# A change to a kernel

A Trainium2 kernel in Tile for eight cores. Each change is traced through the code before it is run; then its result is given, and at the end why.

## The inputs

From the reference program:

~~~python
kernel_name = 'mk_vit_tower_d1_tok_img256_94b556'
~~~

The reference program's inputs, by name, type and shape, before any split over the cores:

~~~text
x: bfloat16 [8, 3, 512, 512]
L0_tok_Wp: bfloat16 [768, 256]
L0_tok_bp: bfloat16 [256]
L0_tok_W1: bfloat16 [2, 256]
L0_tok_b1: bfloat16 [256]
L0_tok_W2: bfloat16 [256, 256]
L0_tok_b2: bfloat16 [256]
L0_attn_ln_gamma: bfloat16 [256]
L0_attn_ln_beta: bfloat16 [256]
L0_attn_W_qkv: bfloat16 [768, 256]
L0_attn_W_gate: bfloat16 [256, 256]
L0_attn_b_gate: bfloat16 [256]
L0_attn_W_final: bfloat16 [256, 256]
L0_attn_b_final: bfloat16 [256]
L0_ffn_W1: bfloat16 [256, 1024]
L0_ffn_b1: bfloat16 [1024]
L0_ffn_Wg: bfloat16 [1024, 8]
L0_ffn_bg: bfloat16 [8]
L0_ffn_Wd: bfloat16 [8, 1024, 256]
L0_ffn_bd: bfloat16 [8, 256]
~~~

## The kernel

This version passes the check below.

~~~python
import concourse.bass as bass
import concourse.tile as tile
from concourse import mybir
from concourse.masks import make_identity
from concourse.kernels.custom_comms.operand import get_peer_info
from concourse.libnrt import PhysicalAddress, logical_to_physical_core_id
AF = mybir.ActivationFunctionType
ALU = mybir.AluOpType
AX = mybir.AxisListType
ET = mybir.EngineType
BF = mybir.dt.bfloat16
F32 = mybir.dt.float32
F16 = mybir.dt.float16
I32 = mybir.dt.int32
U16 = mybir.dt.uint16
PSUM = bass.MemoryType.PSUM
EPS = 1e-5
L_LO, L_HI = 1e-20, 1e30
def phys(arm, r):
    base = arm.logical - arm.logical % 8
    return PhysicalAddress.from_phys(logical_to_physical_core_id(base + r, arm.node_id_4), node_id=arm.node_id_4)
def HTs16(t):
    return t[:].bitcast(F16).rearrange("p a (t r) -> p a t r", r=2)
def input_shard_spec():
    return {"x": (("core_a", "core_b", "hbm"), None, None, None)}
def kernel(tc, ins, outs):
    nc = tc.nc
    out = outs[0]
    const = tc.alloc_tile_pool(name="const", bufs=1)
    V, S, G, PE = nc.vector, nc.scalar, nc.gpsimd, nc.tensor
    S.preload_act_table_set("natural_log_exp_and_others")
    mid = tc.alloc_tile_pool(name="mid", bufs=1)
    xpool = tc.alloc_tile_pool(name="xpool", bufs=1)
    wps = xpool.tile([128, 8, 256], BF, name="wps")
    wsrc = ins["L0_tok_Wp"].rearrange("(c py m s) d -> s (c py) m d", c=3, py=16, m=8, s=2)
    xs = xpool.tile([128, 32, 512], BF, name="xs")
    xin = ins["x"]
    on16 = const.tile([128, 128], F16, name="on16")
    V.memset(on16[:], 1.0)
    wz = xpool.tile([128, 512], F16, name="wz")
    V.memset(wz[:], 0.0)
    V.memset(wps[96:128].rearrange("p a b -> p (a b)").bitcast(F32), 0.0)
    xsz = xs[96:128].rearrange("p a b -> p (a b)").bitcast(F32)
    V.memset(xsz[:, 0:2048], 0.0)
    V.memset(xsz[:, 2048:4096], 0.0)
    def load_x(ch, s, eng):
        for c in range(3):
            p0 = s * 48 + c * 16
            src = xin[0, c].rearrange("(i py) w -> py i w", py=16)[:, ch * 8:(ch + 1) * 8, s:512]
            eng.dma_start(out=xs[p0:p0 + 16, ch * 8:(ch + 1) * 8, 0:512 - s], in_=src)
    vrow1 = const.tile([6, 128], BF, name="vrow1")
    vrows = const.tile([14, 128], BF, name="vrows")
    r = 0
    cols = {}
    for nm, src, n in [("w1", ins["L0_tok_W1"], 4), ("b1", ins["L0_tok_b1"], 2),
                       ("gam", ins["L0_attn_ln_gamma"], 2), ("bet", ins["L0_attn_ln_beta"], 2),
                       ("bg", ins["L0_attn_b_gate"], 2), ("fb1", ins["L0_ffn_b1"], 8)]:
        src = src.rearrange("k (c p) -> (k c) p", p=128) if len(src.shape) > 1 else src.rearrange("(c p) -> c p", p=128)
        if nm in ("w1", "b1"):
            nc.scalar.dma_start(out=vrow1[r:r + n, :], in_=src)
        else:
            G.dma_start(out=vrows[r - 6:r - 6 + n, :], in_=src)
        cols[nm] = r
        r += n
    nc.sync.dma_start(out=wps[0:48], in_=wsrc[0])
    nc.scalar.dma_start(out=wps[48:96], in_=wsrc[1])
    load_x(0, 0, nc.sync)
    load_x(0, 1, nc.scalar)
    w2 = xpool.tile([128, 2, 256], BF, name="w2")
    nc.sync.dma_start(out=w2[:], in_=ins["L0_tok_W2"].rearrange("(a p) c -> p a c", p=128))
    load_x(1, 0, nc.sync)
    load_x(1, 1, nc.sync)
    wqkv = xpool.tile([128, 8, 256], BF, name="wqkv")
    nc.sync.dma_start(out=wqkv[:, 0:6, :], in_=ins["L0_attn_W_qkv"].rearrange("(a p) c -> p a c", p=128))
    nc.sync.dma_start(out=wqkv[:, 6:8, :], in_=ins["L0_attn_W_gate"].rearrange("(a p) c -> p a c", p=128))
    for ch in range(2, 4):
        load_x(ch, 0, nc.sync)
        load_x(ch, 1, nc.sync)
    ident = const.tile([128, 128], BF, name="ident")
    make_identity(nc, ident[:])
    gidx = const.tile([128, 32], F32, name="gidx")
    G.iota(gidx[:], pattern=[[1, 32]], base=0, channel_multiplier=0, allow_small_or_imprecise_dtypes=True)
    rows = const.tile([2, 256], BF, name="rows")
    G.dma_start(out=rows[0:1, :], in_=ins["L0_tok_bp"].rearrange("(o d) -> o d", o=1))
    G.dma_start(out=rows[1:2, :], in_=ins["L0_tok_b2"].rearrange("(o d) -> o d", o=1))
    G.memset(xsz[:, 4096:8192], 0.0)
    bfin = const.tile([1, 256], BF, name="bfin")
    wfn = const.tile([128, 2, 256], BF, name="wfn")
    ffw1 = const.tile([128, 2, 1024], BF, name="ffw1")
    ffwg = const.tile([128, 8, 8], BF, name="ffwg")
    ffbg = const.tile([1, 8], BF, name="ffbg")
    ffbd = const.tile([8, 256], BF, name="ffbd")
    ffwd = const.tile([128, 8, 8, 256], BF, name="ffwd")
    def load_late():
        nc.sync.dma_start(out=wfn[:], in_=ins["L0_attn_W_final"].rearrange("(a p) c -> p a c", p=128))
        nc.sync.dma_start(out=bfin[:], in_=ins["L0_attn_b_final"].rearrange("(o d) -> o d", o=1))
        nc.sync.dma_start(out=ffw1[:], in_=ins["L0_ffn_W1"].rearrange("(a p) c -> p a c", p=128))
        nc.sync.dma_start(out=ffwg[:], in_=ins["L0_ffn_Wg"].rearrange("(a p) c -> p a c", p=128))
        nc.sync.dma_start(out=ffbg[:], in_=ins["L0_ffn_bg"].rearrange("(o d) -> o d", o=1))
        nc.sync.dma_start(out=ffbd[:], in_=ins["L0_ffn_bd"][:, :])
        wdsrc = ins["L0_ffn_Wd"].rearrange("e (k p) d -> p e k d", p=128)
        for k in range(4):
            nc.sync.dma_start(out=ffwd[:, 2 * k:2 * k + 2], in_=wdsrc[:, 2 * k:2 * k + 2])
    id16 = const.tile([128, 128], F16, name="id16")
    V.tensor_copy(id16[:], ident[:])
    ones = const.tile([2, 128], BF, name="ones")
    V.memset(ones[:], 1.0)
    onec = const.tile([128, 1], F32, name="onec")
    V.memset(onec[:], 1.0)
    eps1 = const.tile([128, 2], F32, name="eps1")
    V.memset(eps1[:, 0:1], EPS)
    V.memset(eps1[:, 1:2], EPS * EPS)
    hh = const.tile([128, 8, 256], F32, name="hh")
    n1s = const.tile([128, 8, 256], F16, name="n1s")
    R = const.tile([128, 8, 256], F32, name="R")
    qT = const.tile([128, 2, 1024], F16, name="qT")
    qz = mid.tile([128, 4, 2, 1024], F16, name="qz")
    kT = const.tile([128, 2, 1024], F16, name="kT")
    gT = const.tile([128, 2, 1024], F16, name="gT")
    vv = const.tile([128, 8, 256], F16, name="vv")
    aT = const.tile([128, 2, 1024], F16, name="aT")
    wfT = const.tile([128, 2, 256], BF, name="wfT")
    pv = const.tile([128, 20], F32, name="pv")
    hbg = const.tile([128, 2], F32, name="hbg")
    Lall = const.tile([128, 2, 8, 4], F32, name="Lall")
    nrm = mid.tile([128, 2, 1024], F16, name="nrm")
    n1T = mid.tile([128, 2, 1024], F16, name="n1T")
    wT = mid.tile([128, 2, 1024], BF, name="wT")
    hid = xpool.tile([128, 2, 1024], F16, name="hid")
    psO = tc.alloc_tile_pool(name="psO", bufs=1, space=PSUM)
    man = tc.manual_schedule(engines={ET.PE, ET.Activation})
    man.__enter__()
    accQ = psO.tile([128, 1024], F32, name="acc")
    qslot = [0]
    def qbank():
        qslot[0] ^= 1
        return accQ[:, qslot[0] * 512:qslot[0] * 512 + 512]
    def do_k(ch, gs, eng, pq=None):
        pq = qbank() if pq is None else pq
        cs = slice(ch * 256, ch * 256 + 256)
        for g in gs:
            for c in range(2):
                PE.matmul(pq[:, g * 256:(g + 1) * 256], lhsT=wT[:, c, 256 + g * 128:384 + g * 128], rhs=nrm[:, c, cs],
                          start=(c == 0), stop=(c == 1))
        src = pq[:, gs[0] * 256:(gs[-1] + 1) * 256].rearrange("p (g t) -> p g t", t=256)
        (S.copy if eng is S else V.tensor_copy)(kT[:, gs[0]:gs[-1] + 1, cs], src)
    def do_q(ch, eng):
        pq = qbank()
        cs = slice(ch * 256, ch * 256 + 256)
        for g in range(2):
            for c in range(2):
                PE.matmul(pq[:, g * 256:(g + 1) * 256], lhsT=wT[:, c, g * 128:128 + g * 128], rhs=nrm[:, c, cs],
                          start=(c == 0), stop=(c == 1))
        src = pq.rearrange("p (g t) -> p g t", t=256)
        if eng is S:
            S.mul(qT[:, :, cs], src, 32 ** -0.5)
        else:
            V.tensor_scalar(out=qT[:, :, cs], in0=src, scalar1=32 ** -0.5, scalar2=None, op0=ALU.mult)
    def pad_q(ch, eng):
        cs = slice(ch * 256, ch * 256 + 256)
        for h in range(4):
            hp = slice(32 * h, 32 * h + 32)
            eng.tensor_copy(qz[hp, h, :, cs], qT[hp, :, cs])
    def do_v(ch, eng):
        pq = qbank()
        for u in range(2):
            T = 2 * ch + u
            for c in range(2):
                PE.matmul(pq[:, u * 256:(u + 1) * 256], lhsT=nrm[:, c, T * 128:(T + 1) * 128], rhs=wT[:, c, 512:768],
                          start=(c == 0), stop=(c == 1))
        (S.copy if eng is S else V.tensor_copy)(vv[:, 2 * ch:2 * ch + 2, :], pq.rearrange("p (u d) -> p u d", u=2))
    def do_n1t(half):
        pq = qbank().bitcast(F16)
        for t4 in range(4):
            for c in range(2):
                PE.transpose(pq[:, c * 512 + t4 * 128:c * 512 + (t4 + 1) * 128], n1s[:, half * 4 + t4, c * 128:(c + 1) * 128], id16[:])
        V.tensor_copy(n1T[:, :, half * 512:half * 512 + 512], pq.rearrange("p (c t) -> p c t", c=2))
    def do_gate(half, g):
        pq = qbank()
        hs = slice(half * 512, half * 512 + 512)
        for c in range(2):
            PE.matmul(pq, lhsT=wT[:, c, 768 + g * 128:768 + (g + 1) * 128], rhs=n1T[:, c, hs], start=(c == 0), stop=(c == 1))
        S.activation(out=gT[:, g, hs], in_=pq, func=AF.Tanh, scale=0.5, bias=hbg[:, g:g + 1])
    def do_wf():
        pq = qbank().bitcast(BF)
        for c in range(2):
            for a in range(2):
                PE.transpose(pq[:, c * 256 + a * 128:c * 256 + (a + 1) * 128], wfn[:, a, c * 128:(c + 1) * 128], ident[:])
        V.tensor_scalar(out=wfT[:].rearrange("p a b -> p (a b)"), in0=pq[:, 0:512], scalar1=0.5, scalar2=None, op0=ALU.mult)
    with tc.tile_pool(name="psT", bufs=2, space=PSUM) as psT, \
         tc.tile_pool(name="psE", bufs=4, space=PSUM) as psE, \
         tc.tile_pool(name="wk", bufs=3) as wk:
        def warm(n, w=512):
            for _ in range(n):
                PE.matmul(qbank()[:, 0:w], lhsT=on16[:], rhs=wz[:, 0:w], start=True, stop=True)
        wzf = wz[:].bitcast(F32)
        for h in range(4):
            S.activation(out=qz[:, h].rearrange("p g t -> p (g t)").bitcast(F32).rearrange("p (a b) -> p a b", b=256),
                         in_=wzf.unsqueeze(1).to_broadcast([128, 4, 256]), func=AF.Copy)
        warm(7)
        pt = psT.tile([128, 1024], BF, name="pt")
        PE.transpose(pt[:, 0:6], vrow1[:, :], ident[0:6, 0:6])
        V.tensor_copy(pv[:, 0:6], pt[:, 0:6])
        V.tensor_scalar(out=gidx[:], in0=gidx[:], scalar1=1.0 / 31.0, scalar2=None, op0=ALU.mult)
        for c in range(2):
            pa = wk.tile([128, 32], F32, name="pa")
            pb = wk.tile([128, 32], F32, name="pb")
            V.tensor_scalar(out=pa[:], in0=gidx[:], scalar1=pv[:, cols["w1"] + c:cols["w1"] + c + 1],
                            scalar2=pv[:, cols["b1"] + c:cols["b1"] + c + 1], op0=ALU.mult, op1=ALU.add)
            V.tensor_scalar(out=pb[:], in0=gidx[:], scalar1=pv[:, cols["w1"] + 2 + c:cols["w1"] + 3 + c],
                            scalar2=None, op0=ALU.mult)
            tmp = wk.tile([128, 32, 32], F32, name="postmp")
            V.tensor_tensor(out=tmp[:], in0=pa[:].unsqueeze(2).to_broadcast([128, 32, 32]),
                            in1=pb[:].unsqueeze(1).to_broadcast([128, 32, 32]), op=ALU.add)
            V.tensor_scalar(out=hid[:, c, :], in0=tmp[:].rearrange("p a b -> p (a b)"), scalar1=0.0, scalar2=None, op0=ALU.max)
        pes, mvs, rss = {}, {}, {}
        def patch(ch):
            pes[ch] = psE.tile([128, 2, 256], F32, name="pe")
            for u in range(2):
                T = 2 * ch + u
                for m in range(8):
                    lhsT = xs[:, T * 4:(T + 1) * 4, :].rearrange("p i (j x) -> p (i j) x", x=16)[:, :, 2 * m]
                    PE.matmul(pes[ch][:, u, :], lhsT=lhsT, rhs=wps[:, m, :], start=(u == 0 and m == 0), stop=False)
        def pos(ch):
            for u in range(2):
                T = 2 * ch + u
                for c in range(2):
                    PE.matmul(pes[ch][:, u, :], lhsT=hid[:, c, T * 128:(T + 1) * 128], rhs=w2[:, c, :], start=False, stop=False)
                PE.matmul(pes[ch][:, u, :], lhsT=ones[0:2, 0:128], rhs=rows[0:2, :], start=False, stop=(u == 1))
        def norms(ch, fill=None):
            mv = wk.tile([128, 2, 2], F32, name="mv")
            for u in range(2):
                T = 2 * ch + u
                st = wk.tile([128, 6], F32, name="st")
                V.bn_stats(st[:], pes[ch][:, u, :])
                V.bn_aggr(mv[:, u, :], st[:])
            S.copy(hh[:, 2 * ch:2 * ch + 2, :], pes[ch][:])
            if fill:
                fill()
            ln = wk.tile([128, 2, 2], F32, name="ln")
            S.activation(out=ln[:, 1, :], in_=mv[:, :, 1], func=AF.Ln, scale=1.0 + EPS, bias=eps1[:, 1:2])
            S.activation(out=ln[:, 0, :], in_=mv[:, :, 1], func=AF.Ln, scale=1.0, bias=eps1[:, 0:1])
            rs = wk.tile([128, 2, 2], F32, name="rs")
            S.activation(out=rs[:], in_=ln[:], func=AF.Exp, scale=-0.5)
            mvs[ch], rss[ch] = mv, rs
            for u in range(2):
                T = 2 * ch + u
                G.tensor_scalar(out=n1s[:, T, :], in0=hh[:, T, :], scalar1=mv[:, u, 0:1], scalar2=rs[:, 0, u:u + 1], op0=ALU.subtract, op1=ALU.mult)
        def trans(ch):
            ptn = psT.tile([128, 1024], F16, name="pt")
            for u in range(2):
                T = 2 * ch + u
                n12 = wk.tile([128, 256], F16, name="n12")
                V.tensor_scalar(out=n12[:], in0=hh[:, T, :], scalar1=mvs[ch][:, u, 0:1], scalar2=rss[ch][:, 1, u:u + 1], op0=ALU.subtract, op1=ALU.mult)
                for c in range(2):
                    PE.transpose(ptn[:, c * 256 + u * 128:c * 256 + (u + 1) * 128], n12[:, c * 128:(c + 1) * 128], id16[:])
            for c in range(2):
                V.tensor_scalar(out=nrm[:, c, ch * 256:(ch + 1) * 256], in0=ptn[:, c * 256:(c + 1) * 256],
                                scalar1=pv[:, cols["gam"] + c:cols["gam"] + c + 1],
                                scalar2=pv[:, cols["bet"] + c:cols["bet"] + c + 1], op0=ALU.mult, op1=ALU.add)
        warm(6)
        patch(0)
        pt = psT.tile([128, 1024], BF, name="pt")
        PE.transpose(pt[:, 32:46], vrows[:, :], ident[0:14, 0:14])
        V.tensor_copy(pv[:, 6:20], pt[:, 32:46])
        V.tensor_scalar(out=hbg[:], in0=pv[:, cols["bg"]:cols["bg"] + 2], scalar1=0.5, scalar2=None, op0=ALU.mult)
        patch(1)
        pos(0)
        norms(0)
        pos(1)
        norms(1)
        patch(2)
        pos(2)
        norms(2)
        trans(0)
        patch(3)
        pos(3)
        pw = []
        for c in range(2):
            pw.append(psT.tile([128, 1024], BF, name="pt"))
            for a in range(8):
                PE.transpose(pw[c][:, a * 128:(a + 1) * 128], wqkv[:, a, c * 128:(c + 1) * 128], ident[:])
        norms(3, lambda: S.copy(wT[:, 0, 0:512], pw[0][:, 0:512]))
        S.copy(wT[:, 1, 0:512], pw[1][:, 0:512])
        for c in range(2):
            V.tensor_copy(wT[:, c, 512:1024], pw[c][:, 512:1024])
        warm(2)
        trans(1)
        pk = lambda: psE.tile([128, 2, 256], F32, name="pe")[:].rearrange("p a b -> p (a b)")
        do_k(0, (0, 1), S, pk())
        do_q(0, S)
        warm(2)
        trans(2)
        do_k(1, (0, 1), S, pk())
        warm(2)
        do_k(2, (0, 1), S, pk())
        S.preload_act_table_set("exp_and_others")
        warm(2)
        trans(3)
        do_k(3, (0,), S, pk())
        pad_q(0, V)
        warm(2)
    xpool.release()
    load_late()
    kw = dict(allow_small_or_imprecise_dtypes=True)
    w8 = const.tile([128, 8], F32, name="w8")
    G.iota(w8[:], pattern=[[-1, 8]], base=8, channel_multiplier=0, **kw)
    m128 = const.tile([128, 8], F32, name="m128")
    G.iota(m128[:], pattern=[[128, 8]], base=0, channel_multiplier=0, **kw)
    tokv = const.tile([128, 8], F32, name="tokv")
    G.iota(tokv[:], pattern=[[128, 8]], base=-1024, channel_multiplier=1, **kw)
    pcol = const.tile([128, 1], F32, name="pcol")
    G.iota(pcol[:], pattern=[[0, 1]], base=0, channel_multiplier=1, **kw)
    s15 = const.tile([1, 15], F32, name="s15")
    G.iota(s15[:], pattern=[[1, 15]], base=0, channel_multiplier=0, **kw)
    iq = const.tile([128, 128], F16, name="iq")
    G.iota(iq[:], pattern=[[0, 8], [1, 16]], base=0, channel_multiplier=0, **kw)
    i16 = const.tile([128, 120], F16, name="i16")
    G.iota(i16[:], pattern=[[1, 120]], base=0, channel_multiplier=0, **kw)
    su = const.tile([128, 128], F16, name="su")
    G.iota(su[:], pattern=[[1, 128]], base=0, channel_multiplier=0, **kw)
    V.tensor_scalar(out=su[:], in0=su[:], scalar1=pcol[:, 0:1], scalar2=None, op0=ALU.is_gt)
    M1 = const.tile([128, 9, 8], F16, name="M1")
    V.memset(M1[:], 0.0)
    man.__exit__(None, None, None)
    man = tc.manual_schedule(engines={ET.PE, ET.Activation, ET.DVE})
    man.__enter__()
    psS = tc.alloc_tile_pool(name="psS", bufs=3, space=PSUM, reuse_waits="tile")
    with tc.tile_pool(name="ep", bufs=24) as ep, \
         tc.tile_pool(name="ej", bufs=2) as ej, \
         tc.tile_pool(name="sm", bufs=4) as sm:
        Es, accs, vss = {}, {}, {}
        window = {0: lambda: (do_q(1, V), pad_q(1, G)), 1: lambda: do_v(0, V), 13: lambda: do_v(1, V), 14: lambda: do_k(3, (1,), V), 2: lambda: (do_q(2, V), pad_q(2, G)), 3: lambda: (do_q(3, V), pad_q(3, G)),
                  4: lambda: do_v(2, V), 5: lambda: do_v(3, V), 6: lambda: do_n1t(0), 7: lambda: do_gate(0, 0),
                  8: lambda: do_gate(0, 1), 9: lambda: do_n1t(1), 10: lambda: do_gate(1, 0), 11: lambda: do_gate(1, 1),
                  12: do_wf}
        def pv_mm(u):
            gi, j = u // 2, u % 2
            g, it = gi // 8, gi % 8
            if it == 0 and j == 0:
                accs[g] = psO.tile([128, 1024], F32, name="acc")
            if j == 0:
                rL = sm.tile([128, 4], F32, name="rL")
                V.reciprocal(rL[:], Lall[:, g, it, :])
                vs = sm.tile([128, 4, 32], BF, name="vs")
                V.tensor_tensor(out=vs[:], in0=vv[:, it, g * 128:(g + 1) * 128].rearrange("p (h d) -> p h d", h=4),
                                in1=rL[:].unsqueeze(2).to_broadcast([128, 4, 32]), op=ALU.mult)
                vss[(g, it)] = vs
            for h in range(4):
                PE.matmul(accs[g][32 * h:32 * h + 32, j * 512:(j + 1) * 512], lhsT=vss[(g, it)][:, h, :],
                          rhs=Es[(g, it, h)][:, j * 512:(j + 1) * 512], start=(it == 0), stop=(it == 7))
            if it == 7:
                js = slice(j * 512, j * 512 + 512)
                V.scalar_tensor_tensor(out=aT[:, g, js], in0=gT[:, g, js], scalar=1.0, in1=accs[g][:, js], op0=ALU.add, op1=ALU.mult)
        def row_sum(n):
            junk = ej.tile([128, 1024], BF, name="junk")
            V.tensor_scalar(out=junk[:], in0=Es[(n // 32, (n // 4) % 8, n % 4)][:], scalar1=1.0, scalar2=None, op0=ALU.mult, op1=ALU.add,
                            accum_out=Lall[:, n // 32, (n // 4) % 8, n % 4:n % 4 + 1])
        u, sn, dve = 0, 0, 0.0
        for n in range(64):
            g, it, h = n // 32, (n // 4) % 8, n % 4
            hp = slice(32 * h, 32 * h + 32)
            sp = psS.tile([128, 1024], F32, name="sp")
            for j in range(2):
                PE.matmul(sp[:, j * 512:(j + 1) * 512], lhsT=qz[:, h, g, it * 128:(it + 1) * 128],
                          rhs=kT[:, g, j * 512:(j + 1) * 512], start=True, stop=True)
            E = ep.tile([128, 1024], BF, name="E")
            if n < 62:
                S.activation(out=E[:], in_=sp[:], func=AF.Exp)
            else:
                S.activation(out=E[:], in_=sp[:], func=AF.Exp, accum_out=Lall[:, g, it, h:h + 1])
            Es[(g, it, h)] = E
            if n in window:
                window[n]()
                dve += 0.65
            while sn <= n - 3 and dve + 0.65 <= (n + 1) * 0.9:
                row_sum(sn)
                sn += 1
                dve += 0.65
            dve = max(dve, (n - 1) * 0.9)
            q = u // 2
            if n >= 16 and sn > 4 * q + 3 and n >= 4 * q + 8 and (n % 4 < 2 or q < (n - 12) // 4):
                pv_mm(u)
                u += 1
            if n >= 16 and n % 2 == 0 and n // 2 - 8 < 8:
                T = n // 2 - 8
                G.tensor_tensor(out=R[:, T, :], in0=hh[:, T, :], in1=n1s[:, T, :], op=ALU.add)
        while sn < 62:
            row_sum(sn)
            sn += 1
        S.preload_act_table_set("natural_log_exp_and_others")
        Lf = Lall[:].rearrange("p a b c -> p (a b c)")
        flag = const.tile([1, 1], I32, name="flag")
        cl = sm.tile([128, 64], F32, name="cl")
        V.tensor_scalar(out=cl[:], in0=Lf, scalar1=L_LO, scalar2=L_HI, op0=ALU.max, op1=ALU.min)
        V.tensor_tensor(out=cl[:], in0=cl[:], in1=Lf, op=ALU.not_equal)
        while u < 32:
            pv_mm(u)
            u += 1
        pf = psS.tile([128, 1024], F32, name="sp")
        PE.matmul(pf[0:1, 0:64], lhsT=onec[:], rhs=cl[:], start=True, stop=True)
        V.tensor_reduce(out=flag[:], in_=pf[0:1, 0:64], axis=AX.X, op=ALU.max)
    man.__exit__(None, None, None)
    psS.release()
    psO.release()
    mid.release()
    fv = nc.values_load(flag[0:1, 0:1], min_val=0, max_val=128)
    with tc.If(fv > 0):
        with tc.tile_pool(name="fps", bufs=1, space=PSUM) as fps, tc.tile_pool(name="fb", bufs=1) as fb:
            for g in range(2):
                zz = fb.tile([128, 512], BF, name="zz")
                V.memset(zz[:], 0.0)
                acc = fps.tile([128, 1024], F32, name="facc")
                for j in range(2):
                    PE.matmul(acc[:, j * 512:(j + 1) * 512], lhsT=zz[:, 0:128], rhs=zz[:], start=True, stop=True)
                oacc = fb.tile([128, 1024], F32, name="oacc")
                V.tensor_copy(oacc[:], acc[:])
                with tc.For_i(0, 8) as it:
                    qs = fb.tile([128, 128], F16, name="qs")
                    V.tensor_copy(qs[:], qT[:, g, bass.ds(it * 128, 128)])
                    vsl = fb.tile([128, 128], F16, name="vsl")
                    V.tensor_copy(vsl[:], vv[:, bass.ds(it, 1), g * 128:(g + 1) * 128].rearrange("p o c -> p (o c)"))
                    fL = fb.tile([128, 4], F32, name="fL")
                    fm = fb.tile([128, 4], F32, name="fm")
                    fvs = fb.tile([128, 4, 32], BF, name="fvs")
                    fo = fps.tile([128, 1024], F32, name="fo")
                    for h in range(4):
                        hp = slice(32 * h, 32 * h + 32)
                        sp = fps.tile([128, 1024], F32, name="fsp")
                        for j in range(2):
                            PE.matmul(sp[:, j * 512:(j + 1) * 512], lhsT=qs[hp, :],
                                      rhs=kT[hp, g, j * 512:(j + 1) * 512], start=True, stop=True)
                        V.tensor_reduce(out=fm[:, h:h + 1], in_=sp[:], axis=AX.X, op=ALU.max, negate=True)
                        E = fb.tile([128, 1024], BF, name="fE")
                        S.activation(out=E[:], in_=sp[:], func=AF.Exp, bias=fm[:, h:h + 1], scale=1.0, accum_out=fL[:, h:h + 1])
                        V.reciprocal(fL[:, h:h + 1], fL[:, h:h + 1])
                        V.tensor_scalar(out=fvs[:, h, :], in0=vsl[:, hp], scalar1=fL[:, h:h + 1], scalar2=None, op0=ALU.mult)
                        for j in range(2):
                            PE.matmul(fo[hp, j * 512:(j + 1) * 512], lhsT=fvs[:, h, :], rhs=E[:, j * 512:(j + 1) * 512],
                                      start=True, stop=True)
                    V.tensor_tensor(out=oacc[:], in0=oacc[:], in1=fo[:], op=ALU.add)
                V.scalar_tensor_tensor(out=aT[:, g, :], in0=gT[:, g, :], scalar=1.0, in1=oacc[:], op0=ALU.add, op1=ALU.mult)
    post = tc.alloc_tile_pool(name="post", bufs=1)
    H2 = post.tile([128, 8, 256], F32, name="H2")
    n2T = post.tile([128, 2, 1024], F16, name="n2T")
    HT = post.tile([128, 4, 1024], F32, name="HT")
    with tc.tile_pool(name="psA", bufs=2, space=PSUM, reuse_waits="tile") as psA, \
         tc.tile_pool(name="psB", bufs=2, space=PSUM, reuse_waits="tile") as psB, \
         tc.tile_pool(name="psC", bufs=2, space=PSUM, reuse_waits="tile") as psC, \
         tc.tile_pool(name="psL", bufs=1, space=PSUM, reuse_waits="tile") as psL, \
         tc.tile_pool(name="wk2", bufs=3) as wk:
        lg = psL.tile([128, 8, 8], F32, name="lg")
        with tc.manual_schedule(engines={ET.Activation}):
            for half in range(2):
                ptn = psB.tile([128, 1024], F16, name="ptn")
                mv = wk.tile([128, 4, 2], F32, name="mv2")
                for t4 in range(4):
                    T = half * 4 + t4
                    pa = psA.tile([128, 256], F32, name="pa")
                    PE.matmul(pa[:], lhsT=ones[0:1, 0:128], rhs=bfin[0:1, :], start=True, stop=False)
                    for g in range(2):
                        PE.matmul(pa[:], lhsT=aT[:, g, T * 128:(T + 1) * 128], rhs=wfT[:, g, :], start=False, stop=(g == 1))
                    V.tensor_tensor(out=H2[:, T, :], in0=pa[:], in1=R[:, T, :], op=ALU.add)
                    st = wk.tile([128, 6], F32, name="st2")
                    V.bn_stats(st[:], H2[:, T, :])
                    V.bn_aggr(mv[:, t4, :], st[:])
                ln = wk.tile([128, 4], F32, name="ln2")
                S.activation(out=ln[:], in_=mv[:, :, 1], func=AF.Ln, scale=1.0, bias=eps1[:, 0:1])
                rs = wk.tile([128, 4], F32, name="rs2")
                S.activation(out=rs[:], in_=ln[:], func=AF.Exp, scale=-0.5)
                for t4 in range(4):
                    T = half * 4 + t4
                    n2 = wk.tile([128, 256], F16, name="n2")
                    V.tensor_scalar(out=n2[:], in0=H2[:, T, :], scalar1=mv[:, t4, 0:1], scalar2=rs[:, t4:t4 + 1], op0=ALU.subtract, op1=ALU.mult)
                    for c in range(2):
                        PE.transpose(ptn[:, c * 512 + t4 * 128:c * 512 + (t4 + 1) * 128], n2[:, c * 128:(c + 1) * 128], id16[:])
                hs = slice(half * 512, half * 512 + 512)
                V.tensor_copy(n2T[:, :, hs], ptn[:].rearrange("p (c t) -> p c t", c=2))
            for half in range(2):
                hs = slice(half * 512, half * 512 + 512)
                for k in range(8):
                    ph = psC.tile([128, 512], F32, name="ph")
                    for c in range(2):
                        PE.matmul(ph[:], lhsT=ffw1[:, c, k * 128:(k + 1) * 128], rhs=n2T[:, c, hs], start=(c == 0), stop=(c == 1))
                    S.activation(out=HTs16(HT)[:, k // 2, hs, k % 2], in_=ph[:], func=AF.Gelu, bias=pv[:, cols["fb1"] + k:cols["fb1"] + k + 1], scale=1.0)
                for t4 in range(4):
                    T = half * 4 + t4
                    for k in range(8):
                        PE.matmul(lg[:, T, :], lhsT=HTs16(HT)[:, k // 2, T * 128:(T + 1) * 128, k % 2], rhs=ffwg[:, k, :], start=(k == 0), stop=False)
                    PE.matmul(lg[:, T, :], lhsT=ones[0:1, 0:128], rhs=ffbg[0:1, :], start=False, stop=True)
        ob = post.tile([128, 8, 256], BF, name="ob")
        def warm(n, w=512):
            for _ in range(n):
                wm = psC.tile([128, 512], F32, name="ph")
                PE.matmul(wm[:, 0:w], lhsT=on16[:], rhs=n2T[:, 0, 0:w], start=True, stop=True)
        with tc.manual_schedule(engines={ET.PE}):
            mx = wk.tile([128, 8], F32, name="mx")
            V.tensor_reduce(out=mx[:], in_=lg[:], axis=AX.X, op=ALU.max)
            dl = wk.tile([128, 8, 8], F32, name="dl")
            V.tensor_tensor(out=dl[:], in0=lg[:], in1=mx[:].unsqueeze(2).to_broadcast([128, 8, 8]), op=ALU.subtract)
            cc = wk.tile([128, 8, 8], F32, name="cc")
            V.scalar_tensor_tensor(out=cc[:], in0=dl[:], scalar=0.0, in1=w8[:].unsqueeze(1).to_broadcast([128, 8, 8]),
                                   op0=ALU.is_equal, op1=ALU.mult)
            cm = wk.tile([128, 8], F32, name="cm")
            V.tensor_reduce(out=cm[:], in_=cc[:], axis=AX.X, op=ALU.max)
            V.tensor_tensor(out=M1[:, 0:8, :], in0=cc[:], in1=cm[:].unsqueeze(2).to_broadcast([128, 8, 8]), op=ALU.is_equal)
            ex = wk.tile([128, 8, 8], F32, name="ex")
            S.activation(out=ex[:], in_=dl[:], func=AF.Exp)
            warm(3)
            rx = psL.tile([128, 192], F32, name="rx")
            rk = rx[:, 0:72].rearrange("p (t e) -> p t e", e=8)
            PE.matmul(rk, lhsT=su[:], rhs=M1[:], start=True, stop=False)
            for T in range(8):
                PE.matmul(rk[:, T + 1:9, :], lhsT=on16[:], rhs=M1[:, T:T + 1, :].to_broadcast([128, 8 - T, 8]),
                          start=False, stop=(T == 7))
            warm(8)
            cnt = wk.tile([128, 8], F32, name="cnt")
            V.tensor_copy(cnt[:], rk[:, 8, :])
            gt = wk.tile([128, 8, 8], F32, name="gt")
            V.tensor_tensor(out=gt[:], in0=cnt[:].unsqueeze(2).to_broadcast([128, 8, 8]),
                            in1=m128[:].unsqueeze(1).to_broadcast([128, 8, 8]), op=ALU.is_gt)
            tl = wk.tile([128, 8], F32, name="tl")
            V.tensor_reduce(out=tl[:], in_=gt[:], axis=AX.X, op=ALU.add)
            en = wk.tile([128, 8], F32, name="en")
            V.tensor_tensor_scan(out=en[:], data0=tl[:], data1=tl[:], initial=0.0, op0=ALU.add, op1=ALU.bypass)
            sb = wk.tile([128, 8], F32, name="sb")
            V.tensor_tensor(out=sb[:], in0=en[:], in1=tl[:], op=ALU.subtract)
            V.tensor_scalar(out=sb[:], in0=sb[:], scalar1=128.0, scalar2=None, op0=ALU.mult)
            t1 = wk.tile([128, 8, 8], F32, name="t1")
            V.tensor_tensor(out=t1[:], in0=rk[:, 0:8, :], in1=sb[:].unsqueeze(1).to_broadcast([128, 8, 8]), op=ALU.add)
            V.tensor_tensor(out=t1[:], in0=t1[:], in1=M1[:, 0:8, :], op=ALU.mult)
            slot = wk.tile([128, 8], F32, name="slot")
            V.tensor_reduce(out=slot[:], in_=t1[:], axis=AX.X, op=ALU.add)
            hi = wk.tile([128, 8], F32, name="hi")
            V.tensor_scalar(out=hi[:], in0=slot[:], scalar1=-7.5, scalar2=0.0625, op0=ALU.add, op1=ALU.mult)
            V.tensor_scalar(out=hi[:], in0=hi[:], scalar1=12582912.0, scalar2=12582912.0, op0=ALU.add, op1=ALU.subtract)
            low = wk.tile([128, 8], F32, name="low")
            V.scalar_tensor_tensor(out=low[:], in0=hi[:], scalar=-16.0, in1=slot[:], op0=ALU.mult, op1=ALU.add)
            ce = wk.tile([1, 15, 8], F32, name="ce")
            V.tensor_tensor(out=ce[:], in0=en[0:1, :].unsqueeze(1).to_broadcast([1, 15, 8]),
                            in1=s15[:].unsqueeze(2).to_broadcast([1, 15, 8]), op=ALU.is_le)
            ef = wk.tile([1, 15], F32, name="ef")
            V.tensor_reduce(out=ef[:], in_=ce[:], axis=AX.X, op=ALU.add)
            ei = post.tile([1, 15], I32, name="ei")
            V.tensor_scalar(out=ei[:], in0=ef[:], scalar1=7.0, scalar2=None, op0=ALU.min)
            _, evs = nc.values_load_multi_w_load_instructions(
                ei[0:1, :], engines=[ET.PE], min_val=0, max_val=7,
                skip_runtime_bounds_check_because="a count of at most 8 experts clamped to 7 just above")
            LOW = post.tile([128, 8, 128], F16, name="LOW")
            SCV = post.tile([128, 8, 120], F16, name="SCV")
            ix = rx[:, 72:192]
            for T in range(8):
                V.tensor_scalar(out=LOW[:, T, :], in0=iq[:], scalar1=low[:, T:T + 1], scalar2=None, op0=ALU.is_equal)
                V.tensor_scalar(out=SCV[:, T, :], in0=i16[:], scalar1=hi[:, T:T + 1], scalar2=tokv[:, T:T + 1],
                                op0=ALU.is_equal, op1=ALU.mult)
                if T:
                    warm(1, 256)
                PE.matmul(ix, lhsT=LOW[:, T, :], rhs=SCV[:, T, :], start=(T == 0), stop=(T == 7))
            idx = post.tile([128, 120], U16, name="idx")
            for hf in range(2):
                V.tensor_scalar(out=idx[:, hf * 60:(hf + 1) * 60], in0=ix[:, hf * 60:(hf + 1) * 60], scalar1=1024.0, scalar2=1023.0,
                                op0=ALU.add, op1=ALU.min)
            sloti = post.tile([128, 8], I32, name="sloti")
            V.tensor_copy(sloti[:], slot[:])
            sm_ = wk.tile([128, 8], F32, name="sm_")
            V.tensor_reduce(out=sm_[:], in_=ex[:], axis=AX.X, op=ALU.add)
            pr = post.tile([128, 8], F32, name="pr")
            V.reciprocal(pr[:], sm_[:])
            M1p = post.tile([128, 8, 8], F16, name="M1p")
            V.tensor_tensor(out=M1p[:], in0=M1[:, 0:8, :], in1=pr[:].unsqueeze(2).to_broadcast([128, 8, 8]), op=ALU.mult)
            warm(4)
    HTs = post.tile([128, 4, 1920], F32, name="HTs")
    yd = tc.dram_tile([1920, 256], BF, name="yd")
    yg = post.tile([128, 8, 256], BF, name="yg")
    with tc.tile_pool(name="psY", bufs=5, space=PSUM, reuse_waits="tile") as psY, \
         tc.tile_pool(name="psM", bufs=1, space=PSUM, reuse_waits="tile") as psM, \
         tc.tile_pool(name="wk3", bufs=4) as wk, tc.manual_schedule(engines={ET.PE}):
        for hf in range(2):
            tiles = list(range(7)) if hf == 0 else list(range(7, 15))
            pys = {}
            for kp in range(4):
                G.indirect_copy(HTs[:, kp, hf * 960:(hf + 1) * 960], HT[:, kp, :], idx[:, hf * 60:(hf + 1) * 60], True)
                for st in tiles:
                    if kp == 0 and (st - tiles[0]) % 2 == 0:
                        pys[st] = psY.tile([128, 2, 256], F32, name="py")
                    s0 = st - (st - tiles[0]) % 2
                    for par in range(2):
                        PE.matmul(pys[s0][:, st - s0, :], lhsT=HTs16(HTs)[:, kp, st * 128:(st + 1) * 128, par],
                                  rhs=ffwd[:, bass.ds(evs[st], 1), 2 * kp + par, :].rearrange("p o c -> p (o c)"),
                                  start=(kp == 0 and par == 0 and st == s0),
                                  stop=(kp == 3 and par == 1 and (st > s0 or st == tiles[-1])))
                if hf == 0:
                    if kp == 0:
                        mt = psM.tile([8, 1024], F16, name="mt")
                        for T in range(8):
                            PE.transpose(mt[:, T * 128:(T + 1) * 128], M1p[:, T, :], id16[:])
                        M1T = post.tile([8, 1024], F16, name="M1T")
                        V.tensor_copy(M1T[:], mt[:])
                    else:
                        for T2 in ([0], [1], [2, 3])[kp - 1]:
                            pb = psM.tile([128, 512], F32, name="pb")
                            for u in range(2):
                                T = T2 * 2 + u
                                PE.matmul(pb[:, u * 256:(u + 1) * 256], lhsT=M1T[:, T * 128:(T + 1) * 128], rhs=ffbd[:, :], start=True, stop=True)
                            H2p = H2[:, 2 * T2:2 * T2 + 2, :].rearrange("p a b -> p (a b)")
                            V.tensor_tensor(out=H2p, in0=pb[:], in1=H2p, op=ALU.add)
            for s0 in tiles[::2]:
                n = min(2, tiles[-1] + 1 - s0)
                ys = wk.tile([128, 2, 256], BF, name="ys")
                for u in range(n):
                    if u:
                        S.copy(ys[:, u, :], pys[s0][:, u, :])
                    else:
                        V.tensor_copy(ys[:, u, :], pys[s0][:, u, :])
                nc.sync.dma_start(out=yd[s0 * 128:(s0 + n) * 128, :].rearrange("(u p) d -> p u d", p=128), in_=ys[:, 0:n, :])
    every = post.tile([128, 4, 7, 2, 256], BF, name="every")
    outv = out[:, :, :].rearrange("r (t p) d -> p t r d", p=128)
    with tc.collective(replica_groups=[list(range(8))], shared_outs=[every[:]], sems=4) as cc:
        for q in range(4):
            for T in (2 * q, 2 * q + 1):
                G.indirect_dma_start(out=yg[:, T, :], out_offset=None, in_=yd[:, :],
                                     in_offset=bass.IndirectOffsetOnAxis(ap=sloti[:, T:T + 1], axis=0))
                V.scalar_tensor_tensor(out=ob[:, T, :], in0=yg[:, T, :], scalar=pr[:, T:T + 1], in1=H2[:, T, :],
                                       op0=ALU.mult, op1=ALU.add)
            for arm in tc.SwitchCoreId([ET.Pool, ET.SP], n=256):
                rank = arm.logical % 8
                pa0 = phys(arm, 0)
                if rank != 0:
                    peer = get_peer_info(arm.pa, pa0)
                    cc.remote_dma(every[:, q, rank - 1], ob[:, 2 * q:2 * q + 2, :], remote_sem=cc.sems[q],
                                  pid=peer.peer_pid, routing_id=peer.peer_routing_id, dma_engine_mask=peer.peer_dma_mask)
                else:
                    if q == 0:
                        cc.wait_entry_barrier(synchronizes=[every[:]])
                    inc = sum(get_peer_info(phys(arm, r), pa0).peer_dma_mask.bit_count() for r in range(1, 8))
                    cc.wait_inc(cc.sems[q], inc, acquire=[every[:, q]])
                    for T in (2 * q, 2 * q + 1):
                        nc.sync.dma_start(out=outv[:, T, 0, :], in_=ob[:, T, :])
                    for T in (2 * q, 2 * q + 1):
                        nc.sync.dma_start(out=outv[:, T, 1:8, :], in_=every[:, q, :, T % 2, :])
    post.release()
    const.release()
~~~

## The check

Each version is built for the chip and then run in the instruction-level simulator with its race detector on. The run must end, and the outputs must be finite and agree with the reference within bounds. A version can fail by a data race, a semaphore race, a deadlock, NaN or inf, wrong values, a read of memory that it has not written, or a refusal by the build. The simulator fills memory that was never written with NaN and refuses most reads of bytes that still belong to an earlier tile. Tile gives a tile its slot at its first write; tiles of one tag take their slots in the order in which the code first writes them, while other ready work may be reordered; a deadlock over slots is found when the kernel is built.

## Change 1, to the kernel above

~~~diff
--- before.py
+++ after.py
@@ -130,11 +130,10 @@
     psO = tc.alloc_tile_pool(name="psO", bufs=1, space=PSUM)
     man = tc.manual_schedule(engines={ET.PE, ET.Activation})
     man.__enter__()
-    accQ = psO.tile([128, 1024], F32, name="acc")
     qslot = [0]
     def qbank():
         qslot[0] ^= 1
-        return accQ[:, qslot[0] * 512:qslot[0] * 512 + 512]
+        return (psO.tile([128, 512], F32, name="acc0") if qslot[0] == 0 else psO.tile([128, 512], F32, name="acc1"))[:]
     def do_k(ch, gs, eng, pq=None):
         pq = qbank() if pq is None else pq
         cs = slice(ch * 256, ch * 256 + 256)
@@ -192,7 +191,8 @@
          tc.tile_pool(name="wk", bufs=3) as wk:
         def warm(n, w=512):
             for _ in range(n):
-                PE.matmul(qbank()[:, 0:w], lhsT=on16[:], rhs=wz[:, 0:w], start=True, stop=True)
+                wm = psO.tile([128, 512], F32, name="acc1")
+                PE.matmul(wm[:, 0:w], lhsT=on16[:], rhs=wz[:, 0:w], start=True, stop=True)
         wzf = wz[:].bitcast(F32)
         for h in range(4):
             S.activation(out=qz[:, h].rearrange("p g t -> p (g t)").bitcast(F32).rearrange("p (a b) -> p a b", b=256),
@@ -275,31 +275,31 @@
         trans(0)
         patch(3)
         pos(3)
-        pw = []
+        pw = psT.tile([128, 1024], BF, name="pt")
         for c in range(2):
-            pw.append(psT.tile([128, 1024], BF, name="pt"))
-            for a in range(8):
-                PE.transpose(pw[c][:, a * 128:(a + 1) * 128], wqkv[:, a, c * 128:(c + 1) * 128], ident[:])
-        norms(3, lambda: S.copy(wT[:, 0, 0:512], pw[0][:, 0:512]))
-        S.copy(wT[:, 1, 0:512], pw[1][:, 0:512])
-        for c in range(2):
-            V.tensor_copy(wT[:, c, 512:1024], pw[c][:, 512:1024])
+            for a in range(4):
+                PE.transpose(pw[:, c * 512 + a * 128:c * 512 + (a + 1) * 128], wqkv[:, a, c * 128:(c + 1) * 128], ident[:])
+        norms(3, lambda: S.copy(wT[:, :, 0:512], pw[:].rearrange("p (c w) -> p c w", c=2)))
         warm(2)
         trans(1)
         pk = lambda: psE.tile([128, 2, 256], F32, name="pe")[:].rearrange("p a b -> p (a b)")
         do_k(0, (0, 1), S, pk())
+        qslot[0] = 1
         do_q(0, S)
         warm(2)
         trans(2)
         do_k(1, (0, 1), S, pk())
         warm(2)
         do_k(2, (0, 1), S, pk())
+        pw = psO.tile([128, 512], F32, name="acc1")[:].bitcast(BF)
+        for c in range(2):
+            for a in range(4):
+                PE.transpose(pw[:, c * 512 + a * 128:c * 512 + (a + 1) * 128], wqkv[:, 4 + a, c * 128:(c + 1) * 128], ident[:])
         S.preload_act_table_set("exp_and_others")
-        warm(2)
         trans(3)
         do_k(3, (0,), S, pk())
         pad_q(0, V)
-        warm(2)
+        V.tensor_copy(wT[:, :, 512:1024], pw.rearrange("p (c w) -> p c w", c=2))
     xpool.release()
     load_late()
     kw = dict(allow_small_or_imprecise_dtypes=True)
@@ -337,8 +337,8 @@
         def pv_mm(u):
             gi, j = u // 2, u % 2
             g, it = gi // 8, gi % 8
-            if it == 0 and j == 0:
-                accs[g] = psO.tile([128, 1024], F32, name="acc")
+            if it == 0:
+                accs[(g, j)] = psO.tile([128, 512], F32, name="acc0") if j == 0 else psO.tile([128, 512], F32, name="acc1")
             if j == 0:
                 rL = sm.tile([128, 4], F32, name="rL")
                 V.reciprocal(rL[:], Lall[:, g, it, :])
@@ -347,11 +347,11 @@
                                 in1=rL[:].unsqueeze(2).to_broadcast([128, 4, 32]), op=ALU.mult)
                 vss[(g, it)] = vs
             for h in range(4):
-                PE.matmul(accs[g][32 * h:32 * h + 32, j * 512:(j + 1) * 512], lhsT=vss[(g, it)][:, h, :],
+                PE.matmul(accs[(g, j)][32 * h:32 * h + 32, :], lhsT=vss[(g, it)][:, h, :],
                           rhs=Es[(g, it, h)][:, j * 512:(j + 1) * 512], start=(it == 0), stop=(it == 7))
             if it == 7:
                 js = slice(j * 512, j * 512 + 512)
-                V.scalar_tensor_tensor(out=aT[:, g, js], in0=gT[:, g, js], scalar=1.0, in1=accs[g][:, js], op0=ALU.add, op1=ALU.mult)
+                V.scalar_tensor_tensor(out=aT[:, g, js], in0=gT[:, g, js], scalar=1.0, in1=accs[(g, j)][:], op0=ALU.add, op1=ALU.mult)
         def row_sum(n):
             junk = ej.tile([128, 1024], BF, name="junk")
             V.tensor_scalar(out=junk[:], in0=Es[(n // 32, (n // 4) % 8, n % 4)][:], scalar1=1.0, scalar2=None, op0=ALU.mult, op1=ALU.add,
~~~

### Trace

1. The diff, in order.
- `accQ` (one [128, 1024] F32 tile, tag `acc`) goes. `qbank()` now makes a fresh [128, 512] F32 tile, tag `acc0` or `acc1`, chosen by `qslot`.
- `warm` no longer calls `qbank`; it makes an `acc1` tile each time.
- `pw`: two `pt` tiles become one, holding a = 0..3 for both c. `norms(3, ...)` copies both halves into `wT[:, :, 0:512]` in one S.copy. The V copies of `wT[:, c, 512:1024]` go from here.
- `qslot[0] = 1` is set before `do_q(0, S)`.
- After `do_k(2)` a second `pw` in tag `acc1` takes a = 4..7. Two `warm(2)` calls go. One V.tensor_copy fills `wT[:, :, 512:1024]` after `pad_q(0, V)`.
- `pv_mm`: `accs[g]` becomes `accs[(g, j)]` in `acc0`/`acc1`.

2. PSUM space. [128, 512] F32 is 2048 bytes, one bank, so `psO` with bufs=1 and two tags takes 2 banks, the same as the old 4096-byte `acc`. In phase one `psT` adds 2 × 2048 and `psE` 4 × 2048, giving 2 + 2 + 4 = 8 banks. In phase two `psS` adds 3 × 4096, giving 2 + 6 = 8. It fits exactly. No tile with the old tag `acc` is left: its only other creation was in `pv_mm`, which is rewritten.

3. Type of what `qbank()` returns. The expression ends with `[:]`, so it is an access pattern of [128, 512], as the old slice was. `.bitcast(F16)` in `do_n1t` gives 1024 columns, and `do_wf` reads `pq[:, 0:512]` in BF, all of which its c, a in 0..1 writes. `pq[:, g * 256:...]` in `do_k` still addresses 512 F32. Shapes agree.

4. Does the first `pw` hold the right columns? For c = 0, a = 0..3 the transposes write 0..511; for c = 1, 512..1023. The copy views it as `p (c w)` with c = 2, w = 512, so `wT[:, c, a*128 + r]` gets `wqkv[r, a, c*128 + p]`, the same mapping as before. All 1024 elements are written before S reads. PE issues the transposes before `norms(3)`, and the S.copy depends on them through the tile, so no wait in reverse arises.

5. Slots of tag `pt`, bufs=2. The sequence is: vrow1 in slot A, vrows in B, trans(0) in A, `pw` in B, trans(1) in A, trans(2) in B, trans(3) in A. `pw` needs the V copy of vrows, which precedes. trans(1) needs the V.tensor_scalar reads of trans(0). trans(2) needs the S.copy of `pw`, which sits in `norms(3)`, ahead of `do_k(0)` on the S queue. S there waits on PE for transposes and `pos(3)` and on V for statistics, all earlier. No cycle.

6. Who reads `wT` before the late copy? `do_k` reads columns 256..511 and `do_q` 0..255; both lie in the part S wrote. Columns 512..767 are first read in `do_v(0, V)` at n = 1 and 768 on in `do_gate` at n = 7. The copy `V.tensor_copy(wT[:, :, 512:1024], ...)` is traced before all of these, so they are ordered behind it. If the tracker takes the strided region broadly, the copy merely waits for earlier `do_k` reads, which depend on nothing of the copy.

7. Could the second `pw` be overwritten while it waits for V? It lives in `acc1`. Its first write waits for the release of the last warm tile, which has only a PE write. Between its transposes and the V copy come trans(3) (`psT`), `do_k(3, (0,), S, pk())` (`psE`) and `pad_q` (no PSUM). The `warm(2)` calls, which would have taken `acc1`, are gone from just this stretch. A warm before the copy would have had to wait on a later reader; none exists. Its mapping: column c*512 + a*128 holds `wqkv[:, 4 + a]`, landing at `wT[:, c, 512 + a*128]`, so a = 4, 5 are v and 6, 7 the gate. Correct.

8. `xpool.release()` follows. `wqkv` and `wz` sit in it, and their PE reads were traced before release; the V copy reads only PSUM and writes `wT`, which is in `mid`. Nothing of it reaches into freed SBUF.

9. The qslot run. It starts at 0; nothing in phase one calls `qbank` except `do_q(0)`, since all four `do_k` pass `pk()` and `warm` is separate. Set to 1, it toggles to 0: `acc0`, read by S.mul. Then n = 0 do_q(1) gets `acc1`, which must wait for the V copy of step 7; that copy needs only PE transposes. n = 1 do_v(0) gets `acc0`, after S.mul. n = 6 do_n1t(0) gets `acc1`, n = 7 do_gate gets `acc0`, n = 12 do_wf `acc1`, n = 13 do_v(1) `acc0`, n = 14 do_k(3, (1,)) `acc1`. That last one writes and reads only columns 256..511. Each tile's reader follows its matmuls in code order before the tag is used again.

10. Does a manual DVE order in phase two block a slot? At n = 2, `acc1` waits for V's scaling of do_q(1), issued at n = 0, ahead of any V work of n = 2. V's row sums are delayed to `sn <= n - 3`, needing exps already queued. The PE, S and V queues all run in code order, and each of these waits points backward.

11. `pv_mm`. u = 0 (g 0, it 0, j 0) makes `acc0` after do_v(1)'s copy; u = 1 makes `acc1` after do_k's copy at n = 14. For u = 2..15 the stored tiles are reused, with `start` only at it = 0. At u = 14 V reads `accs[(0, 0)]`; u = 16 then takes `acc0` anew, and u = 17 takes `acc1` after u = 15's read. u = 31 ends with `accs[(1, 1)]`. Outputs at partitions 32h, full 512 columns, one bank. The four groups are in different quadrants, and the Trainium skill's PSUM page says groups in different quadrants of one bank are independent. The V read takes all 128 rows, all written. `vss` is made at j = 0 and used at j = 1, and u advances by one, so the key exists.

12. Bank conflicts. V reading `acc0` at it = 7 meets PE writing `acc1`, a different bank; the next write of `acc0` is a new tile that waits on release. The warm writes are PE alone in `acc1`. The S read of the first `pw` has its bank to itself until trans(2) waits. Every pair is separated.

13. Operand legality. S.copy and V.tensor_copy read BF from PSUM and write SBUF, which both engines may do; transposes write BF to a BF view and F16 to an F16 view, matching their inputs.

14. Weighing. No fault was found. The riskiest access is the late `pw` in `acc1`, consumed by a V copy traced last in phase one and followed by do_q(1) in the same slot; the line `V.tensor_copy(wT[:, :, 512:1024], pw.rearrange(...))`, traced before the window, closes both the data and the slot. The forecast is that the version passes.

Verdict before the run: it passes the check (chance of passing: 88 in 100).

### Result

The version passed the check.

## Why change 1 passed

A near version deadlocked:

~~~text
concourse.bass_interp.DeadlockException: Deadlock detected!
Tile n12_483 (needed by I-484, InstTensorScalarPtr from kernel.py::254) is waiting for a slot of tag 'n12' (without tag= or offset=, a tile's tag is its name) of pool 'wk' (bufs=3); all of that tag's slots are held by n12_450, n12_454, n12_479.
Tile pt_449 (needed by I-452, InstMatmult from kernel.py::256) is waiting for a slot of tag 'pt' (without tag= or offset=, a tile's tag is its name) of pool 'psT' (bufs=2); all of that tag's slots are held by pt_410, pt_419.
If the tiles on a line above must be live at the same time, raise bufs= for their tag or give some of them another tag.
[cut]
~~~

From that version to this one:

~~~diff
--- before.py
+++ after.py
@@ -276,11 +276,9 @@
         patch(3)
         pos(3)
-        pw = []
+        pw = psT.tile([128, 1024], BF, name="pt")
         for c in range(2):
-            pw.append(psT.tile([128, 1024], BF, name="pt"))
-            for a in range(8):
-                PE.transpose(pw[c][:, a * 128:(a + 1) * 128], wqkv[:, a, c * 128:(c + 1) * 128], ident[:])
-        norms(3, lambda: S.copy(wT[:, 0, 0:512], pw[0][:, 0:512]))
-        S.copy(wT[:, 1, 0:512], pw[1][:, 0:512])
+            for a in range(4):
+                PE.transpose(pw[:, c * 512 + a * 128:c * 512 + (a + 1) * 128], wqkv[:, a, c * 128:(c + 1) * 128], ident[:])
+        norms(3, lambda: S.copy(wT[:, :, 0:512], pw[:].rearrange("p (c w) -> p c w", c=2)))
         warm(2)
         trans(1)
@@ -290,16 +288,17 @@
         do_q(0, S)
         warm(2)
-        for c in range(2):
-            S.copy(wT[:, c, 512:1024], pw[c][:, 512:1024])
         trans(2)
         do_k(1, (0, 1), S, pk())
         warm(2)
         do_k(2, (0, 1), S, pk())
+        pw = psO.tile([128, 512], F32, name="acc1")[:].bitcast(BF)
+        for c in range(2):
+            for a in range(4):
+                PE.transpose(pw[:, c * 512 + a * 128:c * 512 + (a + 1) * 128], wqkv[:, 4 + a, c * 128:(c + 1) * 128], ident[:])
         S.preload_act_table_set("exp_and_others")
-        warm(2)
         trans(3)
         do_k(3, (0,), S, pk())
         pad_q(0, V)
-        warm(2)
+        V.tensor_copy(wT[:, :, 512:1024], pw.rearrange("p (c w) -> p c w", c=2))
     xpool.release()
     load_late()
~~~

The place most open to breakage is tag `pt` of pool `psT`, with two slots. Its tiles in code order are vrow1, vrows, `trans(0)`, `pw`, then `trans(1)` to `trans(3)`.

The near version made two `pt` tiles with `pw.append(...)`. Their columns 512:1024 were read only by `S.copy(wT[:, c, 512:1024], pw[c][:, 512:1024])`, coded after `do_q(0, S)`. Its message says pt_449 waits while pt_410 and pt_419 hold both slots. The matmult that needs pt_449 comes from line 256, which the hunk headers place at `PE.transpose(ptn[...` in `trans`, and 410 and 419 lie nine apart, as a tile and its eight transposes do: `trans(1)`'s `ptn` waits against `pw[0]` and `pw[1]`. PE and Activation run in code order under `manual_schedule`. So `do_k(0)`'s matmuls stood behind `trans(1)` on PE, its S copy waited for them, and the freeing copies stood behind that copy: a cycle. The n12 line likely follows from it.

Here `pw` is one `pt` tile. `norms(3, lambda: S.copy(wT[:, :, 0:512], ...))` is its only reader, coded before `trans(1)`, and `trans(1)` takes `trans(0)`'s slot anyway. The other half sits in `acc1` and is drained by V, which phase one does not hold in manual order, before `do_q(1)` takes the slot.

The rule, from the message and the code: a slot is freed only after its tile's last access, so when all of a tag's slots are held, the last accesses of their tiles may not all queue behind the work waiting for a slot. The kernel before the change kept two tiles but drained them by S and `V.tensor_copy` ahead of `trans(1)`.

The trace in hindsight. The forecast was right. Step 5 decided it: it listed the seven `pt` tiles over two slots and placed the `S.copy` of `pw` ahead of `do_k(0)` on the S queue, which is what the near version's second-half copies lacked. Steps 7 and 9 closed the moved half in `acc1`. The run settles the doubts over slots in the build, and over values and data races in the simulator; it settles nothing about the chip. The bank count of 8 in each phase and the `qslot` sequence up to n = 14 recount correctly.

To carry over. When transposes into a small PSUM tag move under manual PE and Activation order, list that tag's tiles by first write and check that the last reader of each slot's holder does not queue behind the matmuls waiting for the slot.
